# A change to a kernel

A Trainium2 kernel in raw Bass. Each change is traced through the code before it is run; then its result is given, and at the end why.

## The inputs

From the reference program:

~~~python
kernel_name = 'mk_xattn_ffn_d2_seqx_r8_2e4a65'
~~~

The reference program's inputs, by name, type and shape:

~~~text
x: float32 [16, 128, 128]
ctx_768: float32 [16, 128, 96]
L0_xattn_wq: float32 [128, 128]
L0_xattn_bq: float32 [128]
L0_xattn_wk: float32 [96, 128]
L0_xattn_bk: float32 [128]
L0_xattn_wv: float32 [96, 128]
L0_xattn_bv: float32 [128]
L0_xattn_wo: float32 [128, 128]
L0_xattn_bo: float32 [128]
L0_ffn_gate_w: float32 [8, 128]
L0_ffn_We: float32 [8, 128, 128]
L1_xattn_Wq: float32 [128, 1024]
L1_xattn_Wk: float32 [96, 1024]
L1_xattn_Wv: float32 [96, 1024]
L1_xattn_Wo: float32 [1024, 128]
L1_xattn_bo: float32 [128]
L1_xattn_q_down: float32 [128, 32]
L1_xattn_q_up: float32 [32, 1024]
L1_xattn_q_alpha: float32 [1]
L1_xattn_k_down: float32 [96, 32]
L1_xattn_k_up: float32 [32, 1024]
L1_xattn_k_alpha: float32 [1]
L1_xattn_v_down: float32 [96, 32]
L1_xattn_v_up: float32 [32, 1024]
L1_xattn_v_alpha: float32 [1]
L1_xattn_o_down: float32 [1024, 32]
L1_xattn_o_up: float32 [32, 128]
L1_xattn_o_alpha: float32 [1]
L1_xattn_Wk_ipa: float32 [96, 1024]
L1_xattn_Wv_ipa: float32 [96, 1024]
L1_ffn_router_w1: float32 [128, 128]
L1_ffn_router_w2: float32 [128, 16]
L1_ffn_w1: float32 [16, 128, 256]
L1_ffn_w2: float32 [16, 128, 256]
L1_ffn_w3: float32 [16, 256, 128]
~~~

## The kernel

This version passes the check below. Parts that the changes do not touch are left out, as marked.

~~~python
from contextlib import ExitStack
import concourse.bass as bass
from concourse import mybir
F32 = mybir.dt.float32
BF16 = mybir.dt.bfloat16
I32 = mybir.dt.int32
ALU = mybir.AluOpType
ACT = mybir.ActivationFunctionType
X = mybir.AxisListType.X
B, S, D = 16, 128, 128
C = 96
H = 16
D0 = D // H
D1 = 64
ID = H * D1
RANK = 32
IPA = 4
ORG = S - IPA
# ... lines 19 to 23 left out
CH = 4
NCH = H // CH
BANK = 512
def named(make, prefix, names):
    return type(prefix, (), {name: make(f"{prefix}_{name}") for name in names.split()})
def after(eng, sem, value):
    if not isinstance(value, int) or value >= 1:
        eng.wait_ge(sem, value)
# ... lines 32 to 47 left out
def build_program(nc, T, out):
    with ExitStack() as ctx:
        def sb(name, shape, dt=F32):
            return ctx.enter_context(nc.sbuf_tensor(name, shape, dt))
        def sem(name):
            return ctx.enter_context(nc.semaphore(name))
        bank = [ctx.enter_context(nc.psum_tensor(f"bank{n}", [128, BANK], F32)) for n in range(8)]
        MAXB = bank[0]
        SCB = bank[1:3]
        OB = bank[3:5]
        PB = bank[5:7]
        TB = bank[7]
        def blocks(b_, rows=128):
            return b_[0:rows, :].rearrange("p (g n) -> p g n", g=CH)
        ident = sb("ident", [128, 128])
        ident_bf = sb("ident_bf", [128, 128], BF16)
        pick = sb("pick", [128, H, 128], BF16)
# ... lines 65 to 72 left out
        class Arena:
            def __init__(self, name, size):
                self.tile, self.size = sb(name, [128, size]), size
                self.again()
            def again(self):
                self.at = 0
            def take(self, shape, dt=F32):
                rows, dims = shape[0], shape[1:]
                n = 1
                for d in dims:
                    n *= d
                words = n if dt in (F32, I32) else n // 2
                assert self.at + words <= self.size, (self.at + words, self.size)
                flat = self.tile[0:rows, self.at:self.at + words]
                self.at += words
                if dt != F32:
                    flat = flat.bitcast(dt)
# ... lines 90 to 105 stand in the diff
        o0T = sb("o0T", [64, 2, 2, 128])
        rsum0 = sb("rsum0", [64, 2, 2, 128])
        hmask = sb("hmask", [128, H])
        v1 = late.take([128, 2, H, D1 + 1])
        negmax = sb("negmax", [128, 128], BF16)
        negmaxT = sb("negmaxT", [128, 2, 128], BF16)
        pT = sb("pT", [128, 2, CH, 128])
        rsum = sb("rsum", [128, 2, H])
        o = sb("o", [128, 2, ID])
        oT = sb("oT", [128, 2, 8, 128])
        wq0 = early.take([D, D])
        wk0 = early.take([C, D])
        bq0 = sb("bq0", [128, 1])
# ... lines 119 to 125 left out
        we = early.take([D, E0, D])
# ... lines 127 to 131 left out
        negtop = sb("negtop", [128, 2, 1])
        ew = sb("ew", [128, 2, E0])
        wsum = sb("wsum", [128, 2, 1])
        ffn_w = sb("ffn_w", [128, 2, E0])
        ys = early.take([128, 2, E0, D])
# ... lines 137 to 142 stand in the diff
        alpha = sb("alpha", [128, 4])
        ipa_k = late.take([D, B, H * IPA])
        ipa_v = sb("ipa_v", [H * IPA, B, D])
        ipa_s = sb("ipa_s", [128, 2, H, IPA])
        ipa_max = sb("ipa_max", [128, 2, H])
        ipa_sum = sb("ipa_sum", [128, 2, H])
        ipa_pT = sb("ipa_pT", [H * IPA, 2, 128])
        early.again()
        wki = early.take([C, ID])
        wvi = early.take([C, ID])
        down = early.take([128, 3, RANK])
        down_o = early.take([128, 8, RANK])
        downT = early.take([RANK, 3 + 8, 128])
        up = early.take([RANK, 3, ID])
        up_o = early.take([RANK, D])
        ctx_ipa = early.take([B * IPA, C])
        ctx_ipaT = early.take([C, B * IPA])
# ... lines 160 to 165 stand in the diff
        rw2 = early.take([D, E1])
        rw2_wide = early.take([D, 8 * (D + E1)])
        ew1 = early.take([D, 2, F1])
        ew2 = early.take([D, 2, F1])
        ew3 = early.take([128, 2, F1 // 128, D])
        count_i = early.take([128, 128], I32)
        count = early.take([128, 128])
        eo_all = early.take([128, B, EG, D])
        xn_all = early.take([128, B, D])
        late.again()
        xgT = late.take([D, B, E1, CAP])
        hs = late.take([128, 2, 2, 512])
        late_mark = late.at
# ... lines 179 to 185 stand in the diff
        ex_max = sb("ex_max", [128, 2, 1])
        ex_sum = sb("ex_sum", [128, 2, 1])
        top = sb("top", [128, 2, CAP])
        top_at = sb("top_at", [128, 2, CAP], mybir.dt.uint32)
        top_at_f = sb("top_at_f", [128, 2, CAP])
        slot_at = sb("slot_at", [128, B, EG])
        slot_w = sb("slot_w", [128, B, EG])
        ipa_v_dram = nc.dram_tensor("ipa_v_scratch", (B, 2 * IPA, 8, D), F32, kind="Internal").ap()
        block = ctx.enter_context(nc.Block())
        made = named(sem, "made", "consts ident pick hmask vm")
        got = named(sem, "got", "x ctx attn0 ffn0 attn1 ipa route stored")
        ln = named(sem, "ln", "stats mv veps rstd")
        phase_end = sem("phase_end")
        A = named(sem, "a", "ctx_in xn tr xc_T qk qm km v q_sb k_sb v_sb q_bf k_bf smax maxed negT negT_sb "
# ... lines 200 to 207 stand in the diff
        G = named(sem, "g", "xn row turned oh got xg")
        X1 = named(sem, "x", "w0 w1 gv silu h eo eo_act eo_dve")
        w_in = (X1.w0, X1.w1)
        Y = named(sem, "y", "row sum x_new stored")
# ... lines 212 to 214 left out
        def act_exp(act, Z, keys, width, b, j):
            act.wait_ge(Z.score, b * NCH + j + 1)
            after(act, Z.pv, b * NCH + j - 1)
            act.activation(pT[0:keys, j % 2, :, :], blocks(SCB[j % 2], keys), ACT.Exp,
                           scale=float(width) ** -0.5).then_inc(Z.exp, 1)
        def dve_max(dve, Z, f, j, column, keys):
            dve.wait_ge(Z.smax, f * NCH + j + 1)
            after(dve, Z.negT, f)
            dve.tensor_reduce(negmax[:, column:column + CH], blocks(MAXB)[:, :, 0:keys], X, ALU.max,
                              negate=True).then_inc(Z.maxed, 1)
        def dve_negmaxT(dve, Z, f, uf, width):
            dve.wait_ge(Z.negT, f + 1)
            dve.tensor_copy(negmaxT[0:width, uf, :], TB[0:width, 0:128]).then_inc(Z.negT_sb, 1)
        def dve_xn(dve, Z, b, u):
            dve.tensor_scalar(xn[:, u, :], x_all[:, b, :], mv[:, b, 0:1], rstd[:, b, :],
                              ALU.subtract, ALU.mult).then_inc(Z.xn, 1)
# ... lines 231 to 235 left out
        def pe_transpose_in(pe, Z, to, f, uf, freed):
            pe.wait_ge(Z.xn, f + 1)
            pe.wait_ge(Z.ctx_in, f + 1)
            after(pe, Z.v_sb, freed)
            pe.transpose(to[:, 0:128], xn[:, uf, :], ident[:, :])
            pe.transpose(to[0:C, 128:256], ctx_in[:, uf, :], ident[:, :]).then_inc(Z.tr, 1)
        def act_transposed_in(act, Z, of, f, uf):
            act.wait_ge(Z.tr, f + 1)
            act.activation(xT[:, uf, :], of[:, 0:128], ACT.Copy).then_inc(Z.xc_T, 1)
            act.activation(cT[:, uf, :], of[0:C, 128:256], ACT.Copy).then_inc(Z.xc_T, 1)
        def pool_ctx(pool, Z, b, u):
            after(pool, Z.tr, b - 1)
            pool.tensor_copy(ctx_in[:, u, :], ctx_all[:, b, :]).then_inc(Z.ctx_in, 1)
        def experts(eng, first, body):
            first(0, 0, 0)
# ... lines 251 to 254 left out
                body(E1 - 4 + q, EG - 1, q)
        def rw2_of(b):
            return rw2_wide[:, 128 * (b % 8):128 * (b % 8) + 128]
        def eo_got(q, half, n):
# ... lines 259 to 268 stand in the diff
            sp.dma_start(ctx_all[:, :, :], T["ctx_768"].rearrange("b s c -> s b c")).then_inc(got.ctx, 16)
            sp.dma_start(wq0[:, :], T["L0_xattn_wq"]).then_inc(got.attn0, 16)
            sp.dma_start(wk0[:, :], T["L0_xattn_wk"]).then_inc(got.attn0, 16)
            for bias, name in ((bq0, "L0_xattn_bq"), (bk0, "L0_xattn_bk")):
                sp.dma_start(bias[:, :], T[name].rearrange("(p a) -> p a", a=1)).then_inc(got.attn0, 16)
            sp.dma_start(wv0[:, :], T["L0_xattn_wv"]).then_inc(got.attn0, 16)
            sp.dma_start(bv0[:, :], T["L0_xattn_bv"].rearrange("(a n) -> a n", a=1).broadcast_to((128, D))).then_inc(got.attn0, 16)
            sp.dma_start(wo0[:, :, :], T["L0_xattn_wo"].rearrange("(a p) n -> p a n", a=2)).then_inc(got.attn0, 16)
# ... lines 277 to 285 stand in the diff
                sp.dma_start(alpha[:, n:n + 1], T[f"L1_xattn_{name}_alpha"].rearrange("(a n) -> a n", a=1)
                             .broadcast_to((128, 1))).then_inc(got.attn1, 16)
            engines_meet(sp, 1)
# ... lines 289 to 302 stand in the diff
            sp.wait_ge(W.out, 16)
            for c in range(8):
                sp.dma_start(ipa_v[8 * c:8 * c + 8, :, :], ipa_v_dram[:, :, c, :].rearrange("b r n -> r b n"))\
                    .then_inc(W.back, 16)
            engines_meet(sp, 3)
            sp.dma_start(rw1[:, :], T["L1_ffn_router_w1"]).then_inc(got.route, 16)
            sp.dma_start(rw2[:, :], T["L1_ffn_router_w2"]).then_inc(got.route, 16)
            def expert_weights(e, q):
                for slot, w in ((ew1, "L1_ffn_w1"), (ew2, "L1_ffn_w2")):
                    sp.dma_start(slot[:, q % 2, :], T[w][e, :, :]).then_inc(w_in[q % 2], 16)
# ... lines 313 to 331 left out
        def _(pool):
            pool.memset(minus_half[:, :], -0.5).then_inc(made.consts, 1)
            pool.memset(ident[:, :], 0.0).then_inc(made.ident, 1)
            pool.memset(ident_bf[:, :], 0.0).then_inc(made.ident, 1)
            pool.memset(pick[:, :, :], 0.0).then_inc(made.pick, 1)
            pool.wait_ge(made.ident, 2)
            for m in (ident, ident_bf):
                pool.affine_select(out=m[:, :], in_=m[:, :], compare_op=ALU.not_equal, fill=1.0, base=0,
                                   pattern=[[-1, 128]], channel_multiplier=1).then_inc(made.ident, 1)
            pool.memset(ones_row[:, :], 1.0).then_inc(made.ident, 1)
            for j in range(2):
                pool.wait_ge(made.pick, j + 1)
                pool.affine_select(out=pick[:, :, :], in_=pick[:, :, :], compare_op=ALU.not_equal, fill=1.0,
                                   base=-64 * j, pattern=[[-1, H], [0, 128]], channel_multiplier=1)\
                    .then_inc(made.pick, 1)
            pool.memset(hmask[:, :], 1.0).then_inc(made.hmask, 1)
            for base, way in ((0, 1), (D0 - 1, -1)):
                pool.wait_ge(made.hmask, 1 if way == 1 else 2)
                pool.affine_select(out=hmask[:, :], in_=hmask[:, :], compare_op=ALU.is_ge, fill=0.0, base=base,
                                   pattern=[[-D0 * way, H]], channel_multiplier=way).then_inc(made.hmask, 1)
            pool.memset(negmax[:, :], 0.0).then_inc(made.consts, 1)
# ... lines 353 to 357 left out
            def body(b, u):
                f, uf = b + 1, 1 - u
# ... lines 360 to 373 left out
            pool.memset(ipa_kT[:, :, :, :, :], 0.0).then_inc(W.zeros, 1)
            pool.memset(ipa_vT[:, :, :, :, :], 0.0).then_inc(W.zeros, 1)
            pool.memset(v1[:, :, :, D1:D1 + 1], 1.0).then_inc(W.zeros, 1)
            pool.memset(negmax[:, :], 0.0).then_inc(W.zeros, 1)
# ... lines 378 to 384 left out
            pool.tensor_copy(rw2_wide[:, :].rearrange("p (b n) -> p b n", b=8)[:, :, 0:E1],
                             rw2[:, :].unsqueeze(1).broadcast_to((D, 8, E1))).then_inc(R.wide, 1)
            def body(b, u):
                f, uf = b + 1, 1 - u
# ... lines 389 to 399 left out
        def _(dve):
# ... lines 401 to 424 left out
                                  rsum0[:, ut, :, :], ALU.mult).then_inc(A.o, 1)
            def body(b, u):
                f, t, uo = b + 1, b - 1, 1 - u
                if there(t):
# ... lines 429 to 435 stand in the diff
                    dve.tensor_tensor(vm[:, uo, :, :, 0:D0],
                                      PB[1][:, 0:D].rearrange("p (a h d) -> p a h d", a=2, h=8),
                                      bv0[:, :].rearrange("p (a h d) -> p a h d", a=2, h=8), ALU.add)\
                        .then_inc(A.v_sb, 1)
                if there(t):
                    dve.wait_ge(A.proj, t + 1)
                    dve_residual(dve, A, t, TB[:, 0:D])
                if there(f):
                    dve_max(dve, A, f, 0, 0, S)
# ... lines 445 to 456 left out
            dve.tensor_copy(gateT[:, :], TB[:, 0:E0]).then_inc(F.gateT, 1)
# ... lines 458 to 461 left out
            def ffn0(b, u):
# ... lines 463 to 468 left out
                other = lg[:, u, :].unsqueeze(1).broadcast_to((128, E0, E0))
                step(2, dve.tensor_reduce(negtop[:, u, :], lg[:, u, :], X, ALU.max, negate=True))
                dve.tensor_tensor(beat[:, u, :, :], other, mine, ALU.is_gt).then_inc(F.step, 1)
# ... lines 472 to 497 left out
            with dve.Fori(0, B // 2 - 1) as i:
                body(i * 2, 0)
                body(i * 2 + 1, 1)
            body(B - 2, 0)
# ... lines 502 to 508 stand in the diff
            dve.tensor_copy(downT[:, 1:3, 0:C], blocks(PB[0], RANK)[:, 1:3, 0:C]).then_inc(W.downT, 1)
            for n in range(2):
                dve.tensor_copy(downT[:, 3 + 4 * n:7 + 4 * n, :], blocks(SCB[n], RANK)).then_inc(W.downT, 1)
            dve.wait_ge(W.alpha, 1)
            for n, (w, rows) in enumerate(((wq1, D), (wk1, C), (wv1, C))):
                for half in range(2):
                    part = w[:, 512 * half:512 * half + 512]
                    dve.wait_ge(W.prod, 2 * n + half + 1)
                    dve.scalar_tensor_tensor(part, bank[2 * n + half][0:rows, :], alpha[0:rows, n:n + 1], part,
                                             ALU.mult, ALU.add).then_inc(W.folded, 1)
            for half in range(2):
                part = wo1[:, 4 * half:4 * half + 4, :]
                dve.wait_ge(W.prod, 7 + half)
                dve.scalar_tensor_tensor(part, blocks(bank[6 + half]), alpha[:, 3:4], part,
                                         ALU.mult, ALU.add).then_inc(W.folded, 1)
            dve.wait_ge(W.ctxT_ps, 1)
            dve.tensor_copy(ctx_ipaT[:, :], bank[0][0:C, 0:B * IPA]).then_inc(W.ctxT, 1)
# ... lines 526 to 531 stand in the diff
                for two in range(2):
                    rows = slice(64 * two, 64 * two + 64)
                    dve.tensor_copy(to[rows, :, :, two, :], bank[3 + n][rows, :].rearrange(
# ... lines 535 to 545 stand in the diff
            engines_meet(dve, 3)
            dve.wait_ge(ln.rstd, 3)
            dve_xn(dve, Z, 0, 0)
            def norm(b, u, j):
                dve.wait_ge(Z.pv, b * NCH + j + 1)
                got_o = OB[j % 2][:, 0:CH * (D1 + 1)].rearrange("p (h d) -> p h d", h=CH)
                sums = rsum[:, u, CH * j:CH * j + CH]
                dve.reciprocal(sums, got_o[:, :, D1]).then_inc(Z.rsum, 1)
                dve.wait_ge(Z.rsum, b * NCH + j + 1)
                dve.tensor_tensor(o[:, u, CH * D1 * j:CH * D1 * (j + 1)].rearrange("p (h d) -> p h d", h=CH),
                                  got_o[:, :, 0:D1], sums.unsqueeze(2).broadcast_to((128, CH, D1)), ALU.mult)\
                    .then_inc(Z.o, 1)
            def ipa_scores(f, uf):
                dve.wait_ge(Z.ipa_score, f + 1)
                sc = TB[:, 0:H * IPA].rearrange("p (h j) -> p h j", h=H)
                dve.tensor_reduce(ipa_max[:, uf, :], sc, X, ALU.max).then_inc(Z.ipa_step, 1)
# ... lines 562 to 564 left out
            def ipa_norm(f, uf):
                dve.wait_ge(Z.ipa_exp, f + 1)
                dve.tensor_reduce(ipa_sum[:, uf, :], ipa_s[:, uf, :, :], X, ALU.add).then_inc(Z.ipa_step, 1)
                dve.wait_ge(Z.ipa_step, f * 3 + 2)
                dve.reciprocal(ipa_sum[:, uf, :], ipa_sum[:, uf, :]).then_inc(Z.ipa_step, 1)
                dve.wait_ge(Z.ipa_step, f * 3 + 3)
                dve.tensor_tensor(ipa_s[:, uf, :, :], ipa_s[:, uf, :, :],
                                  ipa_sum[:, uf, :].unsqueeze(2).broadcast_to((128, H, IPA)), ALU.mult)\
                    .then_inc(Z.ipa_p, 1)
            def body(b, u):
                f, t, uo = b + 1, b - 1, 1 - u
# ... lines 576 to 588 stand in the diff
                if there(f):
                    dve.wait_ge(Z.v0, f + 1)
                    dve.tensor_copy(v1[0:ORG, uo, 0:8, 0:D1], PB[0][0:ORG, :].rearrange("p (h d) -> p h d", h=8))\
                        .then_inc(Z.v0_sb, 1)
                if there(t):
# ... lines 594 to 598 left out
                if there(f):
                    dve_max(dve, Z, f, 0, 0, ORG)
                    dve_max(dve, Z, f, 1, CH, ORG)
                if there(b):
# ... lines 603 to 613 stand in the diff
            engines_meet(dve, 4)
            variances(Z.stats, 4)
            dve.wait_ge(ln.rstd, 4)
            for b in range(B):
                dve.tensor_scalar(xn_all[:, b, :], x_all[:, b, :], mv[:, b, 0:1], rstd[:, b, :],
                                  ALU.subtract, ALU.mult).then_inc(R.xn, 1)
# ... lines 620 to 643 left out
            for t in range(2):
                dve.wait_ge(R.turned, t + 1)
# ... lines 646 to 651 left out
            def body(b, u):
                after(dve, G.got, b - 1)
                dve.tensor_scalar(xn[:, u, :], x_all[:, b, :], mv[:, b, 0:1], rstd[:, b, :],
                                  ALU.subtract, ALU.mult).then_inc(G.xn, 1)
# ... lines 656 to 705 left out
        def _(act):
# ... lines 707 to 709 left out
            def body(b, u):
                f, uf = b + 1, 1 - u
                if there(f):
                    act_transposed_in(act, A, PB[1], f, uf)
                if there(b):
# ... lines 715 to 723 stand in the diff
                    act.wait_ge(A.k_sb, f + 1)
                    for h in range(H):
                        if h == 8 and there(b):
                            act_exp(act, A, S, D0, b, 1)
                        ins = act.activation(km_bf[:, uf, h, :], kT[:, uf, 0, :], ACT.Copy, scale=hmask[:, h:h + 1])
                        if h % CH == CH - 1:
# ... lines 730 to 737 left out
            def body(b, u):
                if there(b):
                    act.wait_ge(F.tr, b + 1)
                    act.activation(xT[:, u, :], (TB, MAXB)[u][:, 0:128], ACT.Copy).then_inc(F.xT, 1)
                t, ut = b - 1, 1 - u
                if there(t):
                    act.wait_ge(F.step, t * FSTEPS + 2)
                    act.activation(ew[:, ut, :], lg[:, ut, :], ACT.Exp, bias=negtop[:, ut, :]).then_inc(F.ex, 1)
# ... lines 746 to 755 left out
            body(B, 0)
            engines_meet(act, 2)
            engines_meet(act, 3)
            def body(b, u):
# ... lines 760 to 765 stand in the diff
                    for half, done in enumerate((Z.oTr0, Z.oTr1)):
                        act.wait_ge(done, t + 1)
                        act.activation(oT[:, uo, 4 * half:4 * half + 4, :], blocks(PB[half]), ACT.Copy)\
                            .then_inc(Z.oT_sb, 1)
# ... lines 770 to 785 stand in the diff
                    act.wait_ge(Z.v1, f + 1)
                    act.activation(v1[0:ORG, uo, 8:16, 0:D1], PB[1][0:ORG, :].rearrange("p (h d) -> p h d", h=8),
                                   ACT.Copy).then_inc(Z.v1_sb, 1)
                    act.wait_ge(Z.ipa_sub, f + 1)
                    act.activation(ipa_s[:, uo, :, :], ipa_s[:, uo, :, :], ACT.Exp, scale=D1 ** -0.5)\
                        .then_inc(Z.ipa_exp, 1)
                if there(b):
                    act_exp(act, Z, ORG, D1, b, 3)
# ... lines 794 to 796 left out
            for n in range(4):
                act.wait_ge(R.tr, n + 1)
                act.activation(xT4[:, n % 2, :, :], blocks(bank[n % 2]), ACT.Copy).then_inc(R.xT, 1)
                act.wait_ge(R.hid, n + 1)
                act.activation(hT4[:, n % 2, 0:4, :], blocks(bank[2 + n % 2]), ACT.Silu).then_inc(R.h, 1)
            for t in range(2):
                act.wait_ge(R.step, t * (4 + 11 + 5) + 1)
                act.activation(probs[:, t, :], bank[4 + t][:, 0:128], ACT.Exp, bias=ex_max[:, t, :]).then_inc(R.ex, 1)
            def body(b, u):
                act.wait_ge(G.turned, b + 1)
                after(act, G.got, b - 1)
                act.activation(oh[:, u, 0:4, :], blocks(bank[u]), ACT.Copy).then_inc(G.oh, 1)
# ... lines 809 to 831 left out
        def _(pe):
            pe.wait_ge(made.ident, 5)
            pe.wait_ge(made.pick, 3)
            pe.wait_ge(made.vm, 2)
            pe.wait_ge(got.attn0, 16 * 8)
# ... lines 837 to 843 stand in the diff
                    pe.wait_ge(A.negT_sb, b + 1)
                    pe.wait_ge(A.qm, b + 1)
                    pe.wait_ge(A.k_sb, b + 1)
                after(pe, A.exp, b * NCH + j - 1)
                for g in range(CH):
                    h = CH * j + g
                    to = blocks(SCB[j % 2])[:, g, :]
                    pe.matmul(to, pick[0:H, h, :], negmaxT[0:H, u, :], start=True, stop=False)
                    mm = pe.matmul(to, kT[:, u, 0, :], qm[:, u, h, :], start=False, stop=True)
# ... lines 853 to 865 left out
            def body(b, u):
# ... lines 867 to 871 left out
                if there(f):
                    pe.wait_ge(A.xc_T, 2 * f + 2)
                    after(pe, A.km, f * NCH)
                    pe.matmul(PB[0][:, 0:128], wq0[:, :], xT[:, uo, :], start=True, stop=True)
                    pe.matmul(PB[0][:, 128:256], wk0[:, :], cT[:, uo, :], start=True, stop=True).then_inc(A.qk, 1)
                    pe.matmul(PB[1][:, 0:D], cT[:, uo, :], wv0[:, :], start=True, stop=True).then_inc(A.v, 1)
                if there(b):
                    scores(b, u, 1)
                if there(t):
# ... lines 881 to 885 left out
                    pe.matmul(TB[:, 0:D], ones_row[:, :], bo0[:, :], start=False, stop=True).then_inc(A.proj, 1)
# ... lines 887 to 904 left out
                if there(f):
                    after(pe, A.x_new, f - 1)
                    pe.wait_ge(A.maxed, f * NCH + NCH)
                    pe.matmul(TB[0:H, 0:128], negmax[:, 0:H], ident_bf[:, :], start=True, stop=True)\
                        .then_inc(A.negT, 1)
# ... lines 910 to 914 left out
            pe.transpose(TB[:, 0:E0], gate_in[:, :], ident[0:E0, 0:E0]).then_inc(F.gate_tr, 1)
            pe.wait_ge(F.gateT, 1)
            def body(b, u):
                if there(b):
                    pe.wait_ge(F.xn, b + 1)
                    after(pe, F.xT, b - 1)
                    pe.transpose((TB, MAXB)[u][:, 0:128], xn[:, u, :], ident[:, :]).then_inc(F.tr, 1)
                t, ut = b - 1, 1 - u
                if there(t):
                    pe.wait_ge(F.xT, t + 1)
                    after(pe, F.ysum, t - 1)
                    pe.matmul(PB[ut][:, 0:E0], xT[:, ut, :], gateT[:, :], start=True, stop=True).then_inc(F.logit, 1)
                    for half in range(2):
                        mm = pe.matmul(blocks((SCB, OB)[ut][half]), xT[:, ut, :], we[:, 4 * half:4 * half + 4, :],
                                       start=True, stop=True)
                    mm.then_inc(F.y, 1)
            body(0, 0)
            body(1, 1)
            with pe.Fori(0, B // 2 - 1) as i:
                body(i * 2 + 2, 0)
# ... lines 935 to 941 stand in the diff
            for n in range(2):
                for c in range(4):
                    mm = pe.transpose(blocks(SCB[n], RANK)[:, c, :], down_o[:, 4 * n + c, :], ident[:, :])
                mm.then_inc(W.turned, 1)
            pe.wait_ge(W.downT, 3)
            for n, rows in enumerate((D, C, C)):
                for half in range(2):
                    pe.matmul(bank[2 * n + half][0:rows, :], downT[:, n, 0:rows], up[:, n, 512 * half:512 * half + 512],
                              start=True, stop=True).then_inc(W.prod, 1)
            for half in range(2):
                for c in range(4):
                    mm = pe.matmul(blocks(bank[6 + half])[:, c, :], downT[:, 3 + 4 * half + c, :], up_o[:, :],
                                   start=True, stop=True)
                mm.then_inc(W.prod, 1)
            pe.wait_ge(W.folded, 1)
            pe.transpose(bank[0][0:C, 0:B * IPA], ctx_ipa[:, :], ident[0:B * IPA, 0:B * IPA]).then_inc(W.ctxT_ps, 1)
            for n in range(2):
                pe.wait_ge(W.folded, 3)
                for c in range(4):
# ... lines 961 to 968 stand in the diff
                                   start=True, stop=True)
                mm.then_inc(W.kv_ps, 1)
            pe.wait_ge(W.wq1T, 2)
            pe.wait_ge(W.kT, 2)
            for n in range(2):
                for c in range(4):
                    mm = pe.matmul(blocks(bank[5 + n])[:, c, :], wq1T[:, 4 * n + c, :],
                                   ipa_kT[:, 4 * n + c, :, :, :], start=True, stop=True)
                mm.then_inc(W.prod, 1)
            pe.wait_ge(W.vT, 2)
            for n in range(2):
                for c in range(4):
                    mm = pe.matmul(blocks(bank[(7, 0)[n]])[:, c, :], ipa_vT[:, 4 * n + c, :, :, :],
# ... lines 982 to 1010 stand in the diff
                if j == 0:
                    pe.wait_ge(Z.v0_sb, b + 1)
                    pe.wait_ge(Z.v1_sb, b + 1)
                after(pe, Z.o, b * NCH + j - 1)
                for g in range(CH):
# ... lines 1016 to 1025 stand in the diff
                if there(f):
                    pe.wait_ge(Z.xn, f + 1)
                    pe.wait_ge(Z.ctx_in, f + 1)
                    after(pe, Z.negT_sb, f)
                    pe.transpose(TB[:, 0:128], xn[:, uo, :], ident[:, :])
                    pe.transpose(TB[0:C, 128:256], ctx_in[:, uo, :], ident[:, :]).then_inc(Z.tr, 1)
                if there(b):
                    scores(b, u, 0)
                if there(t):
                    pe.wait_ge(Z.o, t * NCH + NCH)
                    pe.wait_ge(Z.v0_sb, t + 2) if there(b) else None
                    pe.wait_ge(Z.v1_sb, t + 2) if there(b) else None
                    for half, done in enumerate((Z.oTr0, Z.oTr1)):
                        for c in range(4):
                            n = 4 * half + c
                            mm = pe.transpose(blocks(PB[half])[:, c, :], o[:, uo, 128 * n:128 * n + 128], ident[:, :])
                        mm.then_inc(done, 1)
                if there(b):
                    scores(b, u, 1)
                if there(f):
# ... lines 1046 to 1058 stand in the diff
                        pe.wait_ge(Z.xc_T, 2 * f + 2)
                    for c in range(8):
                        pe.matmul(TB[:, 0:D], oT[:, uo, c, :], wo1[:, c, :], start=(c == 0), stop=False)
                    if isinstance(t, int) and t == 0:
                        pe.wait_ge(W.back, 16 * 8)
                    pe.matmul(TB[:, 0:D], ipa_pT[:, uo, :], ipa_v[:, t, :], start=False, stop=False)
                    pe.matmul(TB[:, 0:D], ones_row[:, :], bo1[:, :], start=False, stop=True).then_inc(Z.proj, 1)
# ... lines 1066 to 1072 stand in the diff
                    after(pe, Z.x_new, f - 1)
                    pe.matmul(TB[:, 0:H * IPA], xT[:, uo, :], ipa_k[:, f, :], start=True, stop=True)\
                        .then_inc(Z.ipa_score, 1)
                if there(b):
                    values(b, u, 1)
# ... lines 1078 to 1085 left out
                if there(f):
                    maxima(f, uo, 2)
                    pe.wait_ge(Z.ipa_p, f + 1)
                    pe.matmul(TB[0:H * IPA, 0:128], ipa_s[:, uo, :, :].rearrange("p h j -> p (h j)"), ident[:, :],
                              start=True, stop=True).then_inc(Z.ipa_turn, 1)
                    maxima(f, uo, 3)
                if there(b):
                    values(b, u, 3)
# ... lines 1094 to 1100 stand in the diff
            for n in range(4):
                pe.wait_ge(R.xn, 4 * n + 4)
                after(pe, R.xT, n - 1)
                for k in range(4):
                    mm = pe.transpose(blocks(bank[n % 2])[:, k, :], xn_all[:, 4 * n + k, :], ident[:, :])
                mm.then_inc(R.tr, 1)
                pe.wait_ge(R.xT, n + 1)
                after(pe, R.h, n - 1)
                pe.matmul(bank[2 + n % 2][:, :], rw1[:, :], xT4[:, n % 2, :, :], start=True, stop=True).then_inc(R.hid, 1)
# ... lines 1110 to 1117 left out
            for t in range(2):
# ... lines 1119 to 1123 left out
                mm.then_inc(R.turned, 1)
            def body(b, u):
# ... lines 1126 to 1129 left out
                mm.then_inc(G.turned, 1)
                pe.wait_ge(G.oh, b + 1)
                after(pe, G.xg, b - 1)
                pe.matmul(bank[2 + u][:, :], xn[:, u, :], oh[:, u, 0:4, :], start=True, stop=True).then_inc(G.got, 1)
# ... lines 1134 to 1186 left out
~~~

## The check

Each version is built for the chip and then run in the instruction-level simulator with its race detector on. The run must end, and the outputs must be finite and agree with the reference within bounds. A version can fail by a data race, a semaphore race, a deadlock, NaN or inf, wrong values, a read of memory that it has not written, or a refusal by the build. The simulator fills memory that was never written with NaN and refuses most reads of bytes that still belong to an earlier tile. The race detector takes semaphore waits and drains, with what follows from them, as order. Queue order serves between TensorE's matmuls and transposes, except in the row-tile case below; on another engine it does not order a compute instruction's write after an earlier compute instruction's read, whatever the distance. It also counts as data races, when nothing orders them, two engines on one PSUM bank and 32-partition quadrant, reads included; two matmuls from different row tiles of one tiling mode into one bank and quadrant; and two Pool instructions in which different Q7 cores both read or both write the same 16 partitions, the cores being counted from each operand's start partition. A wait on an engine's compute instruction covers its earlier compute instructions. Most reads of SBUF or PSUM bytes last written under another tensor's name are refused, padding included.

## Change 1, to the kernel above

~~~diff
--- before.py
+++ after.py
@@ -90,16 +90,17 @@
                 letters = "abcde"[:len(dims)]
                 return flat.rearrange(f"p ({' '.join(letters)}) -> p {' '.join(letters)}",
                                       **dict(zip(letters, dims)))
-        early = Arena("early", 15360)
+        early = Arena("early", 15872)
         late = Arena("late", 11776)
         ctx_in = sb("ctx_in", [128, 2, C])
         xn = sb("xn", [128, 2, D])
         xT = sb("xT", [128, 2, 128])
         cT = sb("cT", [C, 2, 128])
-        qT = sb("qT", [128, 2, 8, 128])
-        kT = sb("kT", [128, 2, 8, 128])
-        q_bf = late.take([128, 2, 8, 128], BF16)
-        k_bf = late.take([128, 2, 8, 128], BF16)
+        qT = sb("qT", [128, 2, 128])
+        q_bf = sb("q_bf", [128, 2, 128], BF16)
+        kT = sb("kT", [128, 2, H, ORG + IPA])
+        x_bf = sb("x_bf", [128, 2, 128], BF16)
+        k_bf = late.take([128, 2, H, 128], BF16)
         qm = early.take([128, 2, H, 128])
         km_bf = early.take([128, 2, H, 128], BF16)
         vm = early.take([128, 2, 2, 8, 136])
@@ -137,6 +138,7 @@
         ysum = sb("ysum", [128, 2, D])
         wq1 = late.take([D, ID])
         wk1 = late.take([C, ID])
+        mT = late.take([C, H, D])
         wv1 = late.take([C, ID])
         wo1 = late.take([128, 8, D])
         bo1 = sb("bo1", [1, D])
@@ -160,6 +162,7 @@
         ipa_kT = early.take([128, 8, B, 2, IPA])
         ipa_vT = early.take([128, 8, B, 2, IPA])
         wq1T = early.take([128, 8, D])
+        wk1T = early.take([128, 8, C])
         ipa_v_rows = early.take([128, 8, D])
         early.again()
         rw1 = early.take([D, D])
@@ -179,7 +182,7 @@
         oh_bf = late.take([128, 2, EG, 128], BF16)
         late.at = late_mark
         sg = late.take([128, 2, 512])
-        xT4, hT4 = pT, qT
+        xT4, hT4 = pT, oT
         oh = kT
         ohw = oT
         probs = sb("probs", [128, 2, 128])
@@ -200,8 +203,8 @@
                             "score exp pv rsum o oTr oT_sb proj x_new stats")
         F = named(sem, "f", "gate_tr gateT lower xn tr xT logit y step ex w ysum ys0 x_new stats")
         FSTEPS = 11
-        W = named(sem, "w", "turned downT alpha folded wq1T_ps wq1T ctxT_ps ctxT kv_ps kT vT zeros prod ipa_k ipa_v_rows out back")
-        Z = named(sem, "z", "ctx_in xn tr xc_T q0 q1 k0 k1 v0 v1 q0_sb q1_sb k0_sb k1_sb v0_sb v1_sb q_bf k_bf "
+        W = named(sem, "w", "wk1T_ps wk1T mT_ps mT turned downT alpha folded wq1T_ps wq1T ctxT_ps ctxT kv_ps kT vT zeros prod ipa_k ipa_v_rows out back")
+        Z = named(sem, "z", "ctx_in xn tr xc_T x_bf k0 k1 k2 k3 v0 v1 k0_sb k1_sb k2_sb k3_sb v0_sb v1_sb k_bf "
                             "smax maxed negT negT_sb score exp pv rsum o oTr0 oTr1 oT_sb proj x_new stats "
                             "ipa_score ipa_step ipa_sub ipa_exp ipa_p ipa_turn ipa_pT")
         R = named(sem, "r", "wide count xn tr xT hid h logit step ex turned slot")
@@ -259,10 +262,6 @@
             return bank[4 + 2 * (q % 2) + half][32 * n:32 * n + 32, 0:2 * D].rearrange("p (k d) -> p k d", k=2)
         def eo_rows(g, q, half, n):
             return eo_all[32 * q:32 * q + 32, :, :, :].rearrange("p (h k n) g d -> p h n g k d", h=2, k=2)[:, half, n, g, :, :]
-        def by_pair(sp, to, w, done):
-            for two in range(2):
-                sp.dma_start(to[:, :].rearrange("k (c t m) -> k t c m", c=8, t=2)[:, two, :, :],
-                             w[:, 512 * two:512 * two + 512].rearrange("k (c m) -> k c m", c=8)).then_inc(done, 16)
         @block.sync
         def _(sp):
             sp.dma_start(x_all[:, :, :], T["x"].rearrange("b s d -> s b d")).then_inc(got.x, 16)
@@ -277,9 +276,8 @@
             sp.dma_start(bo0[:, :], T["L0_xattn_bo"].rearrange("(a n) -> a n", a=1)).then_inc(got.attn0, 16)
             sp.dma_start(gate_in[:, :], T["L0_ffn_gate_w"]).then_inc(got.ffn0, 16)
             sp.dma_start(we[:, :, :], T["L0_ffn_We"].rearrange("e d m -> d e m")).then_inc(got.ffn0, 16)
-            by_pair(sp, wq1, T["L1_xattn_Wq"], got.attn1)
-            by_pair(sp, wk1, T["L1_xattn_Wk"], got.attn1)
-            sp.dma_start(wv1[:, :], T["L1_xattn_Wv"]).then_inc(got.attn1, 16)
+            for w, name in ((wq1, "Wq"), (wk1, "Wk"), (wv1, "Wv")):
+                sp.dma_start(w[:, :], T["L1_xattn_" + name]).then_inc(got.attn1, 16)
             sp.dma_start(wo1[:, :, :], T["L1_xattn_Wo"].rearrange("(c p) n -> p c n", p=128)).then_inc(got.attn1, 16)
             sp.dma_start(bo1[:, :], T["L1_xattn_bo"].rearrange("(a n) -> a n", a=1)).then_inc(got.attn1, 16)
             for n, name in enumerate("qkvo"):
@@ -289,14 +287,11 @@
             engines_meet(sp, 2)
             for n, (name, rows) in enumerate((("q", D), ("k", C), ("v", C))):
                 sp.dma_start(down[0:rows, n, :], T[f"L1_xattn_{name}_down"]).then_inc(got.attn1, 16)
-                if name == "v":
-                    sp.dma_start(up[:, n, :], T[f"L1_xattn_{name}_up"]).then_inc(got.attn1, 16)
-                else:
-                    by_pair(sp, up[:, n, :], T[f"L1_xattn_{name}_up"], got.attn1)
+                sp.dma_start(up[:, n, :], T[f"L1_xattn_{name}_up"]).then_inc(got.attn1, 16)
             sp.dma_start(down_o[:, :, :], T["L1_xattn_o_down"].rearrange("(c p) r -> p c r", p=128)).then_inc(got.attn1, 16)
             sp.dma_start(up_o[:, :], T["L1_xattn_o_up"]).then_inc(got.attn1, 16)
             sp.dma_start(ctx_ipa[:, :], T["ctx_768"][:, ORG:S, :].rearrange("b j c -> b j c")).then_inc(got.attn1, 16)
-            by_pair(sp, wki, T["L1_xattn_Wk_ipa"], got.attn1)
+            sp.dma_start(wki[:, :], T["L1_xattn_Wk_ipa"]).then_inc(got.attn1, 16)
             sp.dma_start(wvi[:, :], T["L1_xattn_Wv_ipa"]).then_inc(got.attn1, 16)
             sp.wait_ge(W.ipa_v_rows, 2)
             sp.dma_start(ipa_v_dram.rearrange("b r c n -> (b r) c n"), ipa_v_rows[:, :, :]).then_inc(W.out, 16)
@@ -429,7 +424,7 @@
                     norm(t, uo)
                 if there(f):
                     dve.wait_ge(A.q_sb, f + 1)
-                    dve.tensor_tensor(qm[:, uo, :, :], qT[:, uo, 0:1, :].broadcast_to((128, H, 128)),
+                    dve.tensor_tensor(qm[:, uo, :, :], qT[:, uo, :].unsqueeze(1).broadcast_to((128, H, 128)),
                                       hmask[:, :].unsqueeze(2).broadcast_to((128, H, 128)), ALU.mult)\
                         .then_inc(A.qm, 1)
                     dve.wait_ge(A.v, f + 1)
@@ -502,7 +497,7 @@
             body(B - 1, 1)
             engines_meet(dve, 2)
             variances(F.stats, 3)
-            dve.wait_ge(got.attn1, 16 * 25)
+            dve.wait_ge(got.attn1, 16 * 20)
             dve.tensor_scalar(alpha[:, :], alpha[:, :], 1.0 / RANK, None, ALU.mult).then_inc(W.alpha, 1)
             dve.wait_ge(W.turned, 3)
             dve.tensor_copy(downT[:, 0, :], PB[0][0:RANK, 0:128])
@@ -526,6 +521,13 @@
             for n in range(2):
                 dve.wait_ge(W.wq1T_ps, n + 1)
                 dve.tensor_copy(wq1T[:, 4 * n:4 * n + 4, :], blocks(bank[1 + n])).then_inc(W.wq1T, 1)
+            for n in range(2):
+                dve.wait_ge(W.wk1T_ps, n + 1)
+                dve.tensor_copy(wk1T[:, 4 * n:4 * n + 4, :], bank[1 + n][:, 0:4 * C].rearrange("p (c k) -> p c k", c=4))\
+                    .then_inc(W.wk1T, 1)
+            for n in range(4):
+                dve.wait_ge(W.mT_ps, n + 1)
+                dve.tensor_copy(mT[:, 4 * n:4 * n + 4, :], blocks(bank[6 + n % 2], C)).then_inc(W.mT, 1)
             dve.wait_ge(W.zeros, 4)
             for n, (to, done) in enumerate(((ipa_kT, W.kT), (ipa_vT, W.vT))):
                 dve.wait_ge(W.kv_ps, n + 1)
@@ -535,11 +537,8 @@
                         "p (c b j) -> p c b j", c=8, b=B)).then_inc(done, 1)
             for n in range(2):
                 dve.wait_ge(W.prod, 9 + n)
-                for two in range(2):
-                    first = IPA * (8 * two + 4 * n)
-                    dve.tensor_copy(ipa_k[:, :, first:first + 4 * IPA].rearrange("p b (c j) -> p c b j", c=4),
-                                    bank[5 + n][:, :].rearrange("p (c b t j) -> p t c b j", c=4, b=B, t=2)
-                                    [:, two, :, :, :]).then_inc(W.ipa_k, 1)
+                dve.tensor_copy(ipa_k[:, :, 32 * n:32 * n + 32].rearrange("p b (c r) -> p c b r", c=4),
+                                bank[5 + n][:, :].rearrange("p (c b r) -> p c b r", c=4, b=B)).then_inc(W.ipa_k, 1)
             for n in range(2):
                 dve.wait_ge(W.prod, 11 + n)
                 dve.tensor_copy(ipa_v_rows[:, 4 * n:4 * n + 4, :], blocks(bank[(7, 0)[n]])).then_inc(W.ipa_v_rows, 1)
@@ -576,13 +575,13 @@
                 if there(t):
                     norm(t, uo, 3)
                 if there(f):
-                    dve.wait_ge(Z.q0, f + 1)
-                    dve.tensor_copy(qT[:, uo, 0:4, :], blocks(PB[0])).then_inc(Z.q0_sb, 1)
+                    dve.wait_ge(Z.k0, f + 1)
+                    dve.tensor_copy(kT[:, uo, 0:4, 0:ORG], blocks(PB[0])[:, :, 0:ORG]).then_inc(Z.k0_sb, 1)
                 if there(b):
                     norm(b, u, 0)
                 if there(f):
-                    dve.wait_ge(Z.k0, f + 1)
-                    dve.tensor_copy(kT[:, uo, 0:4, :], blocks(PB[0])).then_inc(Z.k0_sb, 1)
+                    dve.wait_ge(Z.k2, f + 1)
+                    dve.tensor_copy(kT[:, uo, 8:12, 0:ORG], blocks(PB[0])[:, :, 0:ORG]).then_inc(Z.k2_sb, 1)
                 if there(t):
                     dve.wait_ge(Z.proj, t + 1)
                     dve_residual(dve, Z, t, TB[:, 0:D])
@@ -603,11 +602,11 @@
                     norm(b, u, 2)
                 if there(f):
                     ipa_norm(f, uo)
-                    dve_max(dve, Z, f, 2, 64, ORG)
+                    dve_max(dve, Z, f, 2, 2 * CH, ORG)
                     dve.wait_ge(Z.ipa_turn, f + 1)
                     dve.tensor_copy(ipa_pT[:, uo, :], TB[0:H * IPA, 0:128]).then_inc(Z.ipa_pT, 1)
-                    dve_max(dve, Z, f, 3, 64 + CH, ORG)
-                    dve_negmaxT(dve, Z, f, uo, 128)
+                    dve_max(dve, Z, f, 3, 3 * CH, ORG)
+                    dve_negmaxT(dve, Z, f, uo, H)
                 if there(b + 2):
                     dve_xn(dve, Z, b + 2, u)
             pipelined(dve, body)
@@ -715,9 +714,9 @@
                     act_exp(act, A, S, D0, b, 0)
                 if there(f):
                     act.wait_ge(A.qk, f + 1)
-                    act.activation(qT[:, uf, 0, :], PB[0][:, 0:128], ACT.Identity, bias=bq0[:, :])\
+                    act.activation(qT[:, uf, :], PB[0][:, 0:128], ACT.Identity, bias=bq0[:, :])\
                         .then_inc(A.q_sb, 1)
-                    act.activation(q_bf[:, uf, 0, :], PB[0][:, 0:128], ACT.Identity, bias=bq0[:, :])\
+                    act.activation(q_bf[:, uf, :], PB[0][:, 0:128], ACT.Identity, bias=bq0[:, :])\
                         .then_inc(A.q_bf, 1)
                     act.activation(kT[:, uf, 0, :], PB[0][:, 128:256], ACT.Identity, bias=bk0[:, :])\
                         .then_inc(A.k_sb, 1)
@@ -760,6 +759,8 @@
                 f, t, uo = b + 1, b - 1, 1 - u
                 if there(f):
                     act_transposed_in(act, Z, TB, f, uo)
+                    act.wait_ge(Z.xc_T, 2 * f + 1)
+                    act.activation(x_bf[:, uo, :], xT[:, uo, :], ACT.Copy).then_inc(Z.x_bf, 1)
                 if there(b):
                     act_exp(act, Z, ORG, D1, b, 0)
                 if there(t):
@@ -770,16 +771,15 @@
                 if there(b):
                     act_exp(act, Z, ORG, D1, b, 1)
                 if there(f):
-                    act.wait_ge(Z.q1, f + 1)
-                    act.activation(qT[:, uo, 4:8, :], blocks(PB[1]), ACT.Copy).then_inc(Z.q1_sb, 1)
-                    act.wait_ge(Z.k1, f + 1)
-                    act.activation(kT[:, uo, 4:8, :], blocks(PB[1]), ACT.Copy).then_inc(Z.k1_sb, 1)
-                    for full, low, first, second, done in ((qT, q_bf, Z.q0_sb, Z.q1_sb, Z.q_bf),
-                                                           (kT, k_bf, Z.k0_sb, Z.k1_sb, Z.k_bf)):
-                        act.wait_ge(first, f + 1)
-                        act.wait_ge(second, f + 1)
+                    for n, (done, copied, other) in enumerate(((Z.k1, Z.k1_sb, Z.k0_sb), (Z.k3, Z.k3_sb, Z.k2_sb))):
+                        act.wait_ge(done, f + 1)
+                        act.activation(kT[:, uo, 8 * n + 4:8 * n + 8, 0:ORG], blocks(PB[1])[:, :, 0:ORG], ACT.Copy)\
+                            .then_inc(copied, 1)
+                        act.wait_ge(other, f + 1)
+                        act.wait_ge(copied, f + 1)
                         after(act, Z.smax, (f - 1) * NCH)
-                        act.activation(low[:, uo, :, :], full[:, uo, :, :], ACT.Copy).then_inc(done, 1)
+                        act.activation(k_bf[:, uo, 8 * n:8 * n + 8, 0:ORG], kT[:, uo, 8 * n:8 * n + 8, 0:ORG], ACT.Copy)\
+                            .then_inc(Z.k_bf, 1)
                 if there(b):
                     act_exp(act, Z, ORG, D1, b, 2)
                 if there(f):
@@ -837,7 +837,7 @@
             def maxima(f, uf, j):
                 pe.wait_ge(A.km, f * NCH + j + 1)
                 after(pe, A.maxed, f * NCH + j)
-                pe.matmul(blocks(MAXB), q_bf[:, uf, 0, :], km_bf[:, uf, CH * j:CH * j + CH, :],
+                pe.matmul(blocks(MAXB), q_bf[:, uf, :], km_bf[:, uf, CH * j:CH * j + CH, :],
                           start=True, stop=True).then_inc(A.smax, 1)
             def scores(b, u, j):
                 if j == 0:
@@ -935,7 +935,7 @@
                 body(i * 2 + 3, 1)
             body(B, 0)
             engines_meet(pe, 2)
-            pe.wait_ge(got.attn1, 16 * 25)
+            pe.wait_ge(got.attn1, 16 * 20)
             for n, rows in enumerate((D, C, C)):
                 mm = pe.transpose(PB[0][0:RANK, 128 * n:128 * n + rows], down[0:rows, n, :], ident[0:rows, 0:rows])
             mm.then_inc(W.turned, 1)
@@ -961,8 +961,24 @@
                     mm = pe.transpose(blocks(bank[1 + n])[:, c, :], wq1[:, 128 * (4 * n + c):128 * (4 * n + c + 1)],
                                       ident[:, :])
                 mm.then_inc(W.wq1T_ps, 1)
+            for n in range(2):
+                pe.wait_ge(W.wq1T, n + 1)
+                for c in range(4):
+                    mm = pe.transpose(bank[1 + n][:, C * c:C * c + C], wk1[:, 128 * (4 * n + c):128 * (4 * n + c + 1)],
+                                      ident[0:C, 0:C])
+                mm.then_inc(W.wk1T_ps, 1)
+            pe.wait_ge(W.wk1T, 2)
+            pe.wait_ge(W.folded, 8)
+            for n in range(4):
+                after(pe, W.mT, n - 1)
+                for g in range(CH):
+                    h = CH * n + g
+                    rows = slice(D1 * (h % 2), D1 * (h % 2) + D1)
+                    mm = pe.matmul(blocks(bank[6 + n % 2], C)[:, g, :], wk1T[rows, h // 2, :], wq1T[rows, h // 2, :],
+                                   start=True, stop=True)
+                mm.then_inc(W.mT_ps, 1)
+            pe.wait_ge(W.mT, 4)
             pe.wait_ge(W.ctxT, 1)
-            pe.wait_ge(W.folded, 8)
             for n, w in enumerate((wki, wvi)):
                 for c in range(8):
                     mm = pe.matmul(bank[3 + n][:, 64 * c:64 * c + 64], w[:, 128 * c:128 * c + 128], ctx_ipaT[:, :],
@@ -982,29 +998,23 @@
                                    wo1[:, 4 * n + c, :], start=True, stop=True)
                 mm.then_inc(W.prod, 1)
             engines_meet(pe, 3)
-            def place(j):
-                return slice(D1 * (j // 2), D1 * (j // 2) + D1), CH * (j % 2)
             def maxima(f, uf, j):
-                rows, c0 = place(j)
-                pe.wait_ge(Z.q_bf, f + 1)
-                pe.wait_ge(Z.k_bf, f + 1)
+                if j == 0:
+                    pe.wait_ge(Z.x_bf, f + 1)
+                pe.wait_ge(Z.k_bf, 2 * f + 1 + j // 2)
                 after(pe, Z.maxed, f * NCH + j)
-                for g in range(CH):
-                    mm = pe.matmul(blocks(MAXB)[:, g, 0:ORG], q_bf[rows, uf, c0 + g, :], k_bf[rows, uf, c0 + g, 0:ORG],
-                                   start=True, stop=True)
-                mm.then_inc(Z.smax, 1)
+                pe.matmul(blocks(MAXB)[:, :, 0:ORG], x_bf[:, uf, :], k_bf[:, uf, CH * j:CH * j + CH, 0:ORG],
+                          start=True, stop=True).then_inc(Z.smax, 1)
             def scores(b, u, j):
-                rows, c0 = place(j)
                 if j == 0:
-                    for s in (Z.negT_sb, Z.q0_sb, Z.q1_sb, Z.k0_sb, Z.k1_sb):
+                    for s in (Z.negT_sb, Z.k0_sb, Z.k1_sb, Z.k2_sb, Z.k3_sb):
                         pe.wait_ge(s, b + 1)
                 after(pe, Z.exp, b * NCH + j - 1)
                 for g in range(CH):
-                    c = c0 + g
+                    h = CH * j + g
                     to = blocks(SCB[j % 2], ORG)[:, g, :]
-                    pe.matmul(to, pick[rows.start:rows.start + 8, c, 0:ORG], negmaxT[rows.start:rows.start + 8, u, :],
-                              start=True, stop=False)
-                    mm = pe.matmul(to, kT[rows, u, c, 0:ORG], qT[rows, u, c, :], start=False, stop=True)
+                    pe.matmul(to, pick[0:H, h, 0:ORG], negmaxT[0:H, u, :], start=True, stop=False)
+                    mm = pe.matmul(to, kT[:, u, h, 0:ORG], xT[:, u, :], start=False, stop=True)
                 mm.then_inc(Z.score, 1)
             def values(b, u, j):
                 pe.wait_ge(Z.exp, b * NCH + j + 1)
@@ -1016,10 +1026,11 @@
                     mm = pe.matmul(OB[j % 2][:, (D1 + 1) * g:(D1 + 1) * (g + 1)], pT[0:ORG, j % 2, g, :],
                                    v1[0:ORG, u, CH * j + g, :], start=True, stop=True)
                 mm.then_inc(Z.pv, 1)
-            def into(n, uf, w, src, done, freed_by, f):
+            def keys(n, uf, f, done, freed_by):
                 after(pe, *freed_by)
-                for c in range(4):
-                    mm = pe.matmul(blocks(PB[n])[:, c, :], w[:, 128 * (4 * n + c):128 * (4 * n + c + 1)], src[:, uf, :], start=True, stop=True)
+                for g in range(CH):
+                    mm = pe.matmul(blocks(PB[n % 2])[:, g, 0:ORG], mT[:, CH * n + g, :], cT[:, uf, 0:ORG],
+                                   start=True, stop=True)
                 mm.then_inc(done, 1)
             def body(b, u):
                 f, t, uo = b + 1, b - 1, 1 - u
@@ -1046,13 +1057,13 @@
                     pe.wait_ge(Z.xc_T, 2 * f + 2)
                     if there(t):
                         pe.wait_ge(Z.oT_sb, 2 * t + 2)
-                    into(0, uo, wq1, xT, Z.q0, (Z.v0_sb, f), f)
-                    into(1, uo, wq1, xT, Z.q1, (Z.v1_sb, f), f)
+                    keys(0, uo, f, Z.k0, (Z.v0_sb, f))
+                    keys(1, uo, f, Z.k1, (Z.v1_sb, f))
                 if there(b):
                     values(b, u, 0)
                 if there(f):
-                    into(0, uo, wk1, cT, Z.k0, (Z.q0_sb, f + 1), f)
-                    into(1, uo, wk1, cT, Z.k1, (Z.q1_sb, f + 1), f)
+                    keys(2, uo, f, Z.k2, (Z.k0_sb, f + 1))
+                    keys(3, uo, f, Z.k3, (Z.k1_sb, f + 1))
                 if there(t):
                     pe.wait_ge(Z.oT_sb, 2 * t + 2)
                     if there(f):
@@ -1066,7 +1077,7 @@
                 if there(b):
                     scores(b, u, 2)
                 if there(f):
-                    for n, (done, freed) in enumerate(((Z.v0, Z.k0_sb), (Z.v1, Z.k1_sb))):
+                    for n, (done, freed) in enumerate(((Z.v0, Z.k2_sb), (Z.v1, Z.k3_sb))):
                         pe.wait_ge(freed, f + 1)
                         pe.matmul(PB[n][0:ORG, :], cT[:, uo, 0:ORG], wv1[:, 512 * n:512 * n + 512],
                                   start=True, stop=True).then_inc(done, 1)
@@ -1094,7 +1105,7 @@
                 if there(f):
                     pe.wait_ge(Z.maxed, f * NCH + NCH)
                     pe.wait_ge(Z.ipa_pT, f + 1)
-                    pe.matmul(TB[:, 0:128], negmax[:, :], ident_bf[:, :], start=True, stop=True).then_inc(Z.negT, 1)
+                    pe.matmul(TB[0:H, 0:128], negmax[:, 0:H], ident_bf[:, :], start=True, stop=True).then_inc(Z.negT, 1)
             pipelined(pe, body)
             engines_meet(pe, 4)
             pe.wait_ge(R.wide, 2)
~~~

### Trace

1. The diff in order:
 - `early` grows 15360 to 15872 words. `qT` shrinks to [128,2,128], `kT` grows to [128,2,16,128], `q_bf` and `x_bf` become own tensors, and `k_bf` doubles in `late`.
 - `mT` is added in `late` and `wk1T` in `early`. `hT4` moves from `qT` to `oT`.
 - W gains wk1T_ps, wk1T, mT_ps and mT. Z loses the q names and gains x_bf, k2, k3, k2_sb, k3_sb.
 - `by_pair` goes; weights load in plain column order. The attn1 total becomes 16*20.
 - DVE: layer-0 `qm` index, new wk1T and mT copies (banks 1, 2, 6, 7), `ipa_k` copy, k0/k2 copies, negmax columns.
 - ACT: layer-0 indices, `x_bf`, k1/k3 copies, `k_bf` casts.
 - PE: wk1T transposes, mT matmuls, new `maxima`, `scores`, `keys`, and negT of 16 rows.

2. Space. In `late`: k_bf 2·16·128/2 = 2048, v1 2080, wq1 1024, wk1 1024, mT 2048, wv1 1024, wo1 1024, ipa_k 1024, together 11296 of 11776 on the printed lines. The fold phase of `early` sums to 12032 with wk1T's 768, under 15872. SBUF grows by 2048 (early) − 7168 (qT) + 8192 (kT) + 512 + 512 = 4096 bytes per partition. The full total includes left-out declarations and cannot be formed.

3. attn1 count. First group: 3 weights, wo1, bo1, 4 alphas = 9. Second: 3 downs, 3 ups, down_o, up_o, ctx_ipa, wki, wvi = 11. The sum is 20, matching both waits of `16 * 20`.

4. Does the folded math stay right? With plain order, head h owns columns 64h to 64h+63, which is chunk h//2, rows 64·(h%2) of the transposes. `mT` gets wk1T[rows].T @ wq1T[rows], a [96,128] product over the 64 head dims. `keys` gives mT[:,h,:].T @ cT, [128, 124], and `scores` gives kT.T @ xT, keys by queries. That equals the old K·Q product, so the algebra closes.

5. wk1T transposes. Is all of wk1 folded when read? PE has waited only `W.folded, 3`, while wk1's second half is increment 4. The added `pe.wait_ge(W.wq1T, n + 1)` waits on a DVE copy issued after all eight folds, so that copy covers them. The same wait frees bank 1 (n=0) and bank 2 (n=1), since DVE has copied wq1T out. The outputs of 4·96 = 384 columns fit a bank. This closes.

6. mT matmuls, banks 6 and 7. `pe.wait_ge(W.folded, 8)` clears the fold reads of both banks; `after(pe, W.mT, n - 1)` gives n=2 a wait for 1 and n=3 a wait for 2, so DVE's reads before reuse are ordered too.
 Within one trip, n=0: g=0 has h=0, `rows` 0:64, output bank[6] columns 0:128, partitions 0 to 95. g=1 has h=1, `rows` 64:128, output bank[6] columns 128:256, the same partitions. g=2 returns to 0:64, g=3 to 64:128.
 Question: does anything order g=0 against g=1? Both operands start at partition 0 in one and 64 in the other, with a 64-deep contraction. The Trainium skill's TensorE page takes the tile row from where lhsT and rhs start in SBUF, so these are row tiles 0 and 64 of one tiling mode. Its PSUM page says different row tiles may not access the same bank at the same time and that software must synchronize them; two such writes into one bank and quadrant raise a collision. Disjoint columns do not help, since the rule goes by bank and quadrant.
 The loop has no wait between g=0 and g=1; the only waits stand before the g loop and the only increment is `mm.then_inc(W.mT_ps, 1)` after it. The check states that queue order does not serve across row tiles. Quadrants 0, 1 and 2 of bank 6 are therefore written by two row tiles with nothing between them. The same pattern repeats for n=1 in bank 7 (h=4 to 7), for n=2 and for n=3.

7. Comparison with the removed layout. `by_pair` put heads so that the removed `place(j)` gave one `rows` slice for all four g of a bank, with a wait on `Z.maxed` or `Z.exp` before the half changed. The new mT loop alternates halves inside one bank, so that protection does not carry over to it.

8. Could the row tiles be a misreading, as K=64 might run as a full array? The operands at partitions 64:128 have to occupy array rows 64 to 127, and the operands at 0:64 rows 0 to 63. The two instructions use different row halves in the same mode (96 output columns both). The suspicion stands.

9. Remaining layer-1 chain. `keys(0)` into PB[0] waits `Z.v0_sb, f`, and `keys(2)` waits `Z.k0_sb, f + 1`; v0 waits `Z.k2_sb`. The odd bank does the same with k1_sb and k3_sb on ACT. DVE's order is k0, norm(b,0), k2; PE's order is keys 0 and 1, values(b,0), keys 2 and 3. No cycle shows. `k_bf` reuse waits `Z.smax` of the previous f, and `maxima` j=0,1 waits 2f+1, j=2,3 waits 2f+2, matching two increments per f. These matmuls use 128 or 96 or 16 rows starting at partition 0.

10. `hT4` on `oT`: its PE readers in layer-1 routing have left-out lines, and `ohw` shares it now. Routing feeds logits into the softmax and R.turned before the G bodies start on DVE, which orders what is printed. Layer-1 reads of `oT` end before engines_meet 4.

11. Weighing. Counts, arena sizes and algebra check out on the printed lines. The mT loop places unsynchronized matmuls from row tiles 0 and 64 in one bank and the same quadrants, on every schedule, in the fold phase ahead of the rewritten layer-1 attention. The forecast is a data race reported there as a PSUM bank conflict between row tiles.

Verdict before the run: it fails with a data race (chance of passing: 5 in 100).

### Result

The version failed with a data race.

~~~text
PsumBankConflict: PSUM bank conflict (core 0): PE WRITE(bank6) and the earlier PE WRITE(bank6) both use PSUM bank 6, partitions 0-31, and nothing orders them: the earlier instruction is PE instruction #1084 and engine PE is only synchronized with PE instructions through #1083. PSUM collision: two Tensor Engine matmuls from different row tiles (stationary operands at SBUF partitions 0 and 64, tiling mode 64x128) write the same PSUM bank quadrant (partitions 0-95 and 0-95) without ordering. The PE array runs different row tiles of one tiling mode concurrently; on trn2 this is NRT error 1004 (PSUM_COLLISION) at 4 or more fp32 columns per matmul and silently wrong sums at 1-2 columns.
Prior Instruction I-3622 :  PE Matmult wait:S[w_folded]>=8 out=[dt.float32@bank6_set:[[512, 96], [1, 128]]] in=[dt.float32@early_set+9216:[[15872, 64], [1, 128]], dt.float32@early_set+10240:[[15872, 64], [1, 96]]] start_tensor_calc=True stop_tensor_calc=True tile_size=(64, 128) tile_position=(0, 0) 
Current Instruction I-3623 :  PE Matmult out=[dt.float32@bank6_set+128:[[512, 96], [1, 128]]] in=[dt.float32@early_set+1025024:[[15872, 64], [1, 128]], dt.float32@early_set+1026048:[[15872, 64], [1, 96]]] start_tensor_calc=True stop_tensor_calc=True tile_size=(64, 128) tile_position=(64, 0) 
~~~

## Trying a fix

Step 6 found this: the two PE writes named, into `bank6` partitions 0-95, are trip n=0's g=0 at `tile_position=(0, 0)` and g=1 at (64, 0), since `h = CH * n + g` alternates `h % 2`. A repair has to give each bank heads of one parity only.

~~~diff
--- before.py
+++ after.py
@@ -528,5 +528,6 @@
             for n in range(4):
                 dve.wait_ge(W.mT_ps, n + 1)
-                dve.tensor_copy(mT[:, 4 * n:4 * n + 4, :], blocks(bank[6 + n % 2], C)).then_inc(W.mT, 1)
+                eight = mT[:, 8 * (n // 2):8 * (n // 2) + 8, :].rearrange("k (g t) d -> k g t d", t=2)
+                dve.tensor_copy(eight[:, :, n % 2, :], blocks(bank[6 + n % 2], C)).then_inc(W.mT, 1)
             dve.wait_ge(W.zeros, 4)
             for n, (to, done) in enumerate(((ipa_kT, W.kT), (ipa_vT, W.vT))):
@@ -973,5 +974,5 @@
                 after(pe, W.mT, n - 1)
                 for g in range(CH):
-                    h = CH * n + g
+                    h = 8 * (n // 2) + 2 * g + n % 2
                     rows = slice(D1 * (h % 2), D1 * (h % 2) + D1)
                     mm = pe.matmul(blocks(bank[6 + n % 2], C)[:, g, :], wk1T[rows, h // 2, :], wq1T[rows, h // 2, :],
~~~

Trips 0 and 2 now write bank 6 from row tile 0 only, trips 1 and 3 bank 7 from row tile 64 only; the waits on `W.folded` and `W.mT` separate them from other users. The copy scatters four blocks to every second head, covering all 16 once. No count or space total moves. The risk left is a hidden fault in the rewritten layer-1 attention or a left-out line, since the run stopped before it. Chance of passing: 84 in 100.

The patched version passed the check.

The pass confirms that giving each bank heads of one parity removes the collision, and that the permuted copy keeps head order; the patched version was not run on a chip. The patch cures the fault, adds no wait and gives up no part of the change. "A repair has to give each bank heads of one parity only" is too strong: a wait between heads of different parity would also order them. No other printed loop needs mending.

## Why change 1 failed

The deciding rule comes from the message and from the Trainium skill's PSUM page: different row tiles of one tiling mode run concurrently and must not write one bank and quadrant unsynchronized. Before the change this loop did not exist; the 64-row matmuls of layer 1 took one half per group, with a wait on DVE or ACT before the other half used the bank. The fault is not confined to the simulator: both sources give the chip's error for writes this wide.

The trace in hindsight. Step 6 decided it, and step 8 tested the array halves.

Step 9 has one false detail: "`k_bf` reuse waits `Z.smax` of the previous f". The line on ACT is `after(act, Z.smax, (f - 1) * NCH)`, which counts the groups 0 to f-2, so it covers f-2, the earlier user of that slot. The step's list of 128, 96 or 16 rows also leaves out `values`, which it names in the chain and which contracts over the 124 rows of `pT[0:ORG, ...]`, likewise from partition 0.

Step 10 rested partly on left-out readers of `oT`. Step 2 could not form the full SBUF total. The patched version passed with that aliasing and those sizes untouched, so both doubts are settled for the simulator.

To carry over. When matmuls over operands of 64 rows or fewer are packed into one PSUM bank, list each one's start partition beside its bank and quadrants. Matmuls from different row tiles of one tiling mode, such as those at partitions 0 and 64 here, that write the same quadrants need separate banks or a wait or an explicit drain between them, even at disjoint columns.
